# Reordering of the scratch writes, output stores, copy-buffer clears and the tail of the per-window additions across the sync, gpsimd and scalar queues

A Trainium2 kernel in raw Bass, reviewed for correctness before it was run.

## The reference

~~~python
import numpy as np
import jax
import jax.numpy as jnp
def _softmax(x, axis=-1):
    return jax.nn.softmax(x, axis=axis)
def _gelu(x):
    return jax.nn.gelu(x, approximate=True)
def _silu(x):
    return jax.nn.silu(x)
def _sigmoid(x):
    return jax.nn.sigmoid(x)
def _layernorm(x, axis=-1, eps=1e-05):
    m = jnp.mean(x, axis=axis, keepdims=True)
    v = jnp.var(x, axis=axis, keepdims=True)
    return (x - m) / jnp.sqrt(v + eps)
def _scatter_add(tgt, idx, src, axis=0):
    return tgt.at[idx].add(src)
def _segment_sum(src, seg, n):
    return jax.ops.segment_sum(src, seg, n)
kernel_name = 'mk_conv_preact_d2_conv_nchw512_r2_f55387'
def setup_inputs(seed: int=0):
    np.random.seed(seed)
    _w = jnp.asarray
    def _rec_inputs():
        import jax
        import jax.numpy as jnp
        _gk = jax.random.key(seed)
        x = -0.000125 + 0.9999 * jax.random.normal(jax.random.fold_in(_gk, 1), (16, 256, 32, 32), jnp.float32)
        return x
    x = _rec_inputs()
    def _L0_conv_setup():
        import jax, jax.numpy as jnp
        from jax import lax
        import numpy as np
        key = jax.random.key(seed)
        ks = jax.random.split(key, 16)
        N, C, H, W = (16, 256, 32, 32)
        Cm, planes, k = (64, 256, 5)
        s = 0.05
        return {'x': jax.random.normal(ks[0], (N, C, H, W), jnp.float32), 'conv_w': jax.random.normal(ks[1], (Cm, C, 1, 1), jnp.float32) * s, 'conv_b': jax.random.normal(ks[2], (Cm,), jnp.float32) * s, 'conv_k_w': jax.random.normal(ks[3], (1, 2, 1, 1), jnp.float32) * s, 'conv_k_b': jax.random.normal(ks[4], (1,), jnp.float32) * s, 'conv_k2_w': jax.random.normal(ks[5], (1, 2, 1, 1), jnp.float32) * s, 'conv_k2_b': jax.random.normal(ks[6], (1,), jnp.float32) * s, 'conv_kernel_w': jax.random.normal(ks[7], (k * k, 1, 1, 1), jnp.float32) * s, 'conv_kernel_b': jax.random.normal(ks[8], (k * k,), jnp.float32) * s, 'conv_kernel2_w': jax.random.normal(ks[9], (9, 1, 1, 1), jnp.float32) * s, 'conv_kernel2_b': jax.random.normal(ks[10], (9,), jnp.float32) * s, 'adap_bias': jax.random.normal(ks[11], (Cm,), jnp.float32) * s, 'atrous_bias': jax.random.normal(ks[12], (Cm,), jnp.float32) * s, 'fuse_w': jax.random.normal(ks[13], (planes, 2 * Cm, 1, 1), jnp.float32) * s, 'fuse_b': jax.random.normal(ks[14], (planes,), jnp.float32) * s}
    _L0_conv_all = _L0_conv_setup()
    _L0_conv_in = {k: v for k, v in _L0_conv_all.items() if k in ('conv_w', 'conv_b', 'conv_k_w', 'conv_k_b', 'conv_k2_w', 'conv_k2_b', 'conv_kernel_w', 'conv_kernel_b', 'conv_kernel2_w', 'conv_kernel2_b', 'adap_bias', 'atrous_bias', 'fuse_w', 'fuse_b')}
    del _L0_conv_all
    def _L1_conv_setup():
        import jax, jax.numpy as jnp
        import numpy as np
        BLOCK = 8
        HALO = 4
        HEADS = 16
        DIM = 256
        def rel_to_abs(x):
            b, l, m = x.shape
            r = (m + 1) // 2
            x = jnp.pad(x, ((0, 0), (0, 0), (0, 1)))
            flat = x.reshape(b, l * (m + 1))
            flat = jnp.pad(flat, ((0, 0), (0, m - l)))
            return flat.reshape(b, l + 1, m)[:, :l, m - r:]
        def relative_logits_1d(q, rel_k):
            b, H, W, _ = q.shape
            r = (rel_k.shape[0] + 1) // 2
            logits = jnp.einsum('bxyd,rd->bxyr', q, rel_k)
            logits = rel_to_abs(logits.reshape(b * H, W, 2 * r - 1)).reshape(b, H, W, r)
            return jnp.broadcast_to(logits[:, :, None], (b, H, r, W, r))
        def rel_pos_emb(q, rel_h, rel_w, block):
            B, n, d = q.shape
            r = (rel_w.shape[0] + 1) // 2
            qb = q.reshape(B, block, block, d)
            wl = relative_logits_1d(qb, rel_w)
            wl = wl.transpose(0, 1, 3, 2, 4).reshape(B, block * block, r * r)
            hl = relative_logits_1d(qb.transpose(0, 2, 1, 3), rel_h)
            hl = hl.transpose(0, 3, 1, 4, 2).reshape(B, block * block, r * r)
            return wl + hl
        def halo_forward(x, Wq, Wkv, Wout_w, Wout_b, rel_h, rel_w):
            b, c, h, w = x.shape
            block, halo, heads = (BLOCK, HALO, HEADS)
            dh = c // heads
            scale = dh ** (-0.5)
            K = block + 2 * halo
            nbh, nbw = (h // block, w // block)
            nb = nbh * nbw
            q_inp = x.reshape(b, c, nbh, block, nbw, block).transpose(0, 2, 4, 3, 5, 1)
            q_inp = q_inp.reshape(b * nb, block * block, c)
            xp = jnp.pad(x, ((0, 0), (0, 0), (halo, halo), (halo, halo)))
            rows = (jnp.arange(nbh) * block)[:, None] + jnp.arange(K)[None, :]
            cols = (jnp.arange(nbw) * block)[:, None] + jnp.arange(K)[None, :]
            patches = xp[:, :, rows[:, None, :, None], cols[None, :, None, :]]
            kv_inp = patches.transpose(0, 2, 3, 4, 5, 1).reshape(b * nb, K * K, c)
            q = q_inp @ Wq.T
            kv = kv_inp @ Wkv.T
            k, v = jnp.split(kv, 2, axis=-1)
            def split_heads(t):
                B, n, _ = t.shape
                return t.reshape(B, n, heads, dh).transpose(0, 2, 1, 3).reshape(B * heads, n, dh)
            q = split_heads(q) * scale
            k = split_heads(k)
            v = split_heads(v)
            sim = jnp.einsum('bid,bjd->bij', q, k)
            sim = sim + rel_pos_emb(q, rel_h, rel_w, block)
            onesp = jnp.pad(jnp.ones((h, w), x.dtype), ((halo, halo), (halo, halo)))
            mpatch = onesp[rows[:, None, :, None], cols[None, :, None, :]]
            mpatch = mpatch.reshape(nb, K * K) > 0
            mask = jnp.broadcast_to(mpatch[None, :, None, None, :], (b, nb, heads, 1, K * K))
            mask = mask.reshape(b * nb * heads, 1, K * K)
            neg = -jnp.finfo(sim.dtype).max
            sim = jnp.where(mask, neg, sim)
            attn = jax.nn.softmax(sim, axis=-1)
            out = jnp.einsum('bij,bjd->bid', attn, v)
            out = out.reshape(b * nb, heads, block * block, dh).transpose(0, 2, 1, 3)
            out = out.reshape(b * nb, block * block, c)
            out = out @ Wout_w.T + Wout_b
            out = out.reshape(b, nbh, nbw, block, block, c).transpose(0, 5, 1, 3, 2, 4)
            return out.reshape(b, c, h, w)
        key = jax.random.key(seed)
        ks = jax.random.split(key, 7)
        dh = DIM // HEADS
        rel_scale = dh ** (-0.5)
        rel_size = BLOCK + 2 * HALO
        return {'x': jax.random.normal(ks[0], (8, DIM, 40, 40), jnp.float32), 'Wq': jax.random.normal(ks[1], (DIM, DIM), jnp.float32) * 0.02, 'Wkv': jax.random.normal(ks[2], (2 * DIM, DIM), jnp.float32) * 0.02, 'Wout_w': jax.random.normal(ks[3], (DIM, DIM), jnp.float32) * 0.02, 'Wout_b': jnp.zeros((DIM,), jnp.float32), 'rel_h': jax.random.normal(ks[4], (2 * rel_size - 1, dh), jnp.float32) * rel_scale, 'rel_w': jax.random.normal(ks[5], (2 * rel_size - 1, dh), jnp.float32) * rel_scale}
    _L1_conv_all = _L1_conv_setup()
    _L1_conv_in = {k: v for k, v in _L1_conv_all.items() if k in ('Wq', 'Wkv', 'Wout_w', 'Wout_b', 'rel_h', 'rel_w')}
    del _L1_conv_all
    return {'x': x, 'L0_conv_conv_w': _L0_conv_in['conv_w'], 'L0_conv_conv_b': _L0_conv_in['conv_b'], 'L0_conv_conv_k_w': _L0_conv_in['conv_k_w'], 'L0_conv_conv_k_b': _L0_conv_in['conv_k_b'], 'L0_conv_conv_k2_w': _L0_conv_in['conv_k2_w'], 'L0_conv_conv_k2_b': _L0_conv_in['conv_k2_b'], 'L0_conv_conv_kernel_w': _L0_conv_in['conv_kernel_w'], 'L0_conv_conv_kernel_b': _L0_conv_in['conv_kernel_b'], 'L0_conv_conv_kernel2_w': _L0_conv_in['conv_kernel2_w'], 'L0_conv_conv_kernel2_b': _L0_conv_in['conv_kernel2_b'], 'L0_conv_adap_bias': _L0_conv_in['adap_bias'], 'L0_conv_atrous_bias': _L0_conv_in['atrous_bias'], 'L0_conv_fuse_w': _L0_conv_in['fuse_w'], 'L0_conv_fuse_b': _L0_conv_in['fuse_b'], 'L1_conv_Wq': _L1_conv_in['Wq'], 'L1_conv_Wkv': _L1_conv_in['Wkv'], 'L1_conv_Wout_w': _L1_conv_in['Wout_w'], 'L1_conv_Wout_b': _L1_conv_in['Wout_b'], 'L1_conv_rel_h': _L1_conv_in['rel_h'], 'L1_conv_rel_w': _L1_conv_in['rel_w']}
def reference(x, L0_conv_conv_w, L0_conv_conv_b, L0_conv_conv_k_w, L0_conv_conv_k_b, L0_conv_conv_k2_w, L0_conv_conv_k2_b, L0_conv_conv_kernel_w, L0_conv_conv_kernel_b, L0_conv_conv_kernel2_w, L0_conv_conv_kernel2_b, L0_conv_adap_bias, L0_conv_atrous_bias, L0_conv_fuse_w, L0_conv_fuse_b, L1_conv_Wq, L1_conv_Wkv, L1_conv_Wout_w, L1_conv_Wout_b, L1_conv_rel_h, L1_conv_rel_w):
    import jax
    import jax.numpy as jnp
    def _L0_conv_ref(x, conv_w, conv_b, conv_k_w, conv_k_b, conv_k2_w, conv_k2_b, conv_kernel_w, conv_kernel_b, conv_kernel2_w, conv_kernel2_b, adap_bias, atrous_bias, fuse_w, fuse_b):
        import jax, jax.numpy as jnp
        from jax import lax
        import numpy as np
        N, C, H, W = x.shape
        Cm = conv_w.shape[0]
        kk = conv_kernel_w.shape[0]
        k = int(round(kk ** 0.5))
        pad = (k - 1) // 2
        cw = conv_w[:, :, 0, 0]
        f = jax.nn.relu(jnp.einsum('nchw,oc->nohw', x, cw) + conv_b[None, :, None, None])
        g = jax.nn.relu(jnp.einsum('nc,oc->no', x.mean((2, 3)), cw) + conv_b)
        wk = conv_kernel_w[:, 0, 0, 0]
        K_img = g[:, :, None] * wk[None, None, :] + conv_kernel_b[None, None, :]
        K_dom = K_img.mean(0)
        gk = jax.nn.relu(conv_k_w[0, 0, 0, 0] * K_img + conv_k_w[0, 1, 0, 0] * K_dom[None] + conv_k_b[0])
        Wd = gk.reshape(N * Cm, 1, k, k)
        wk2 = conv_kernel2_w[:, 0, 0, 0]
        K2_img = g[:, :, None] * wk2[None, None, :] + conv_kernel2_b[None, None, :]
        K2_dom = K2_img.mean(0)
        gk2 = jax.nn.relu(conv_k2_w[0, 0, 0, 0] * K2_img + conv_k2_w[0, 1, 0, 0] * K2_dom[None] + conv_k2_b[0])
        W2 = gk2.reshape(N * Cm, 1, 3, 3)
        fr = f.reshape(1, N * Cm, H, W)
        y1 = lax.conv_general_dilated(fr, Wd, (1, 1), [(pad, pad), (pad, pad)], feature_group_count=N * Cm)
        y1 = y1.reshape(N, Cm, H, W) + adap_bias[None, :, None, None]
        y2 = lax.conv_general_dilated(fr, W2, (1, 1), [(2, 2), (2, 2)], rhs_dilation=(2, 2), feature_group_count=N * Cm)
        y2 = y2.reshape(N, Cm, H, W) + atrous_bias[None, :, None, None]
        y = jnp.concatenate([y1, y2], axis=1)
        out = jnp.einsum('nchw,oc->nohw', y, fuse_w[:, :, 0, 0]) + fuse_b[None, :, None, None]
        return out
    def _L1_conv_ref(x, Wq, Wkv, Wout_w, Wout_b, rel_h, rel_w):
        import jax, jax.numpy as jnp
        import numpy as np
        BLOCK = 8
        HALO = 4
        HEADS = 16
        DIM = 256
        def rel_to_abs(x):
            b, l, m = x.shape
            r = (m + 1) // 2
            x = jnp.pad(x, ((0, 0), (0, 0), (0, 1)))
            flat = x.reshape(b, l * (m + 1))
            flat = jnp.pad(flat, ((0, 0), (0, m - l)))
            return flat.reshape(b, l + 1, m)[:, :l, m - r:]
        def relative_logits_1d(q, rel_k):
            b, H, W, _ = q.shape
            r = (rel_k.shape[0] + 1) // 2
            logits = jnp.einsum('bxyd,rd->bxyr', q, rel_k)
            logits = rel_to_abs(logits.reshape(b * H, W, 2 * r - 1)).reshape(b, H, W, r)
            return jnp.broadcast_to(logits[:, :, None], (b, H, r, W, r))
        def rel_pos_emb(q, rel_h, rel_w, block):
            B, n, d = q.shape
            r = (rel_w.shape[0] + 1) // 2
            qb = q.reshape(B, block, block, d)
            wl = relative_logits_1d(qb, rel_w)
            wl = wl.transpose(0, 1, 3, 2, 4).reshape(B, block * block, r * r)
            hl = relative_logits_1d(qb.transpose(0, 2, 1, 3), rel_h)
            hl = hl.transpose(0, 3, 1, 4, 2).reshape(B, block * block, r * r)
            return wl + hl
        def halo_forward(x, Wq, Wkv, Wout_w, Wout_b, rel_h, rel_w):
            b, c, h, w = x.shape
            block, halo, heads = (BLOCK, HALO, HEADS)
            dh = c // heads
            scale = dh ** (-0.5)
            K = block + 2 * halo
            nbh, nbw = (h // block, w // block)
            nb = nbh * nbw
            q_inp = x.reshape(b, c, nbh, block, nbw, block).transpose(0, 2, 4, 3, 5, 1)
            q_inp = q_inp.reshape(b * nb, block * block, c)
            xp = jnp.pad(x, ((0, 0), (0, 0), (halo, halo), (halo, halo)))
            rows = (jnp.arange(nbh) * block)[:, None] + jnp.arange(K)[None, :]
            cols = (jnp.arange(nbw) * block)[:, None] + jnp.arange(K)[None, :]
            patches = xp[:, :, rows[:, None, :, None], cols[None, :, None, :]]
            kv_inp = patches.transpose(0, 2, 3, 4, 5, 1).reshape(b * nb, K * K, c)
            q = q_inp @ Wq.T
            kv = kv_inp @ Wkv.T
            k, v = jnp.split(kv, 2, axis=-1)
            def split_heads(t):
                B, n, _ = t.shape
                return t.reshape(B, n, heads, dh).transpose(0, 2, 1, 3).reshape(B * heads, n, dh)
            q = split_heads(q) * scale
            k = split_heads(k)
            v = split_heads(v)
            sim = jnp.einsum('bid,bjd->bij', q, k)
            sim = sim + rel_pos_emb(q, rel_h, rel_w, block)
            onesp = jnp.pad(jnp.ones((h, w), x.dtype), ((halo, halo), (halo, halo)))
            mpatch = onesp[rows[:, None, :, None], cols[None, :, None, :]]
            mpatch = mpatch.reshape(nb, K * K) > 0
            mask = jnp.broadcast_to(mpatch[None, :, None, None, :], (b, nb, heads, 1, K * K))
            mask = mask.reshape(b * nb * heads, 1, K * K)
            neg = -jnp.finfo(sim.dtype).max
            sim = jnp.where(mask, neg, sim)
            attn = jax.nn.softmax(sim, axis=-1)
            out = jnp.einsum('bij,bjd->bid', attn, v)
            out = out.reshape(b * nb, heads, block * block, dh).transpose(0, 2, 1, 3)
            out = out.reshape(b * nb, block * block, c)
            out = out @ Wout_w.T + Wout_b
            out = out.reshape(b, nbh, nbw, block, block, c).transpose(0, 5, 1, 3, 2, 4)
            return out.reshape(b, c, h, w)
        return halo_forward(x, Wq, Wkv, Wout_w, Wout_b, rel_h, rel_w)
    def _gn(v, G=32, eps=1e-05):
        B_, C_, H_, W_ = v.shape
        g = v.reshape(B_, G, C_ // G, H_, W_)
        m = jnp.mean(g, axis=(2, 3, 4), keepdims=True)
        s = jnp.var(g, axis=(2, 3, 4), keepdims=True)
        return ((g - m) / jnp.sqrt(s + eps)).reshape(v.shape)
    def _ln_c(v, eps=1e-06):
        m = jnp.mean(v, axis=1, keepdims=True)
        s = jnp.var(v, axis=1, keepdims=True)
        return (v - m) / jnp.sqrt(s + eps)
    def _ln_t(v, eps=1e-05):
        m = jnp.mean(v, axis=-1, keepdims=True)
        s = jnp.var(v, axis=-1, keepdims=True)
        return (v - m) / jnp.sqrt(s + eps)
    def _to_tokens(v):
        B_, C_, H_, W_ = v.shape
        return v.reshape(B_, C_, H_ * W_).transpose(0, 2, 1)
    def _from_tokens(t, like):
        B_, C_, H_, W_ = like.shape
        return t.transpose(0, 2, 1).reshape(B_, C_, H_, W_)
    x = x + _L0_conv_ref(_gn(x), L0_conv_conv_w, L0_conv_conv_b, L0_conv_conv_k_w, L0_conv_conv_k_b, L0_conv_conv_k2_w, L0_conv_conv_k2_b, L0_conv_conv_kernel_w, L0_conv_conv_kernel_b, L0_conv_conv_kernel2_w, L0_conv_conv_kernel2_b, L0_conv_adap_bias, L0_conv_atrous_bias, L0_conv_fuse_w, L0_conv_fuse_b)
    x = x + _L1_conv_ref(_gn(x), L1_conv_Wq, L1_conv_Wkv, L1_conv_Wout_w, L1_conv_Wout_b, L1_conv_rel_h, L1_conv_rel_w)
    return x
_drawn_inputs = setup_inputs
def setup_inputs(seed=0):
    import zlib
    import numpy as np
    out = dict(_drawn_inputs(seed))
    spreads = {'L1_conv_Wout_b': (0.0, 0.1)}
    factors = {'L0_conv_conv_b': 8.0,
     'L0_conv_conv_k2_w': 8.0,
     'L0_conv_conv_kernel2_w': 8.0,
     'L0_conv_conv_kernel2_b': 8.0,
     'L0_conv_adap_bias': 2.872,
     'L0_conv_atrous_bias': 3.274,
     'L1_conv_Wkv': 8.0,
     'L1_conv_Wout_w': 8.0}
    for name, (base, spread) in spreads.items():
        noise = np.random.default_rng([zlib.crc32(name.encode()), seed]).standard_normal(out[name].shape)
        drawn = base * np.exp(spread * noise) if base else spread * noise
        out[name] = jnp.asarray(drawn.astype(out[name].dtype))
    for name, factor in factors.items():
        out[name] = (out[name] * factor).astype(out[name].dtype)
    return out
~~~

## The kernel before

This version passed the check below.

Parts that the change does not touch are left out, as marked.

~~~python
from contextlib import ExitStack
import numpy as np
import concourse.bass as bass
from concourse import mybir
F32 = mybir.dt.float32
BF16 = mybir.dt.bfloat16
ALU = mybir.AluOpType
ACT = mybir.ActivationFunctionType
AX = mybir.AxisListType
N, C, H, W = 16, 256, 32, 32
HW = H * W
HALF = HW // 2
NC2 = C // 128
CM = 64
GROUP = 8
EPS = 1e-5
BATCH = 4
BATCHES = N // BATCH
LO, HI = slice(0, 64), slice(64, 128)
PITCH = 17
QUADS = 9
PLANE = QUADS * PITCH
SPLIT = 8
FCH = SPLIT * PLANE
IMG = CM * FCH
SET = 16 * PLANE
GROUPS = 16
KROWS = 128
LEAD = 4
RUN = GROUPS * PLANE
COPY = RUN + LEAD
WCOL = 2 * 4 * 2 * 2
WIDE = WCOL * 4
WALL = GROUPS * WIDE
PALL = GROUPS * WCOL
WIN = 16
KEYS = WIN * WIN
IN0, IN1 = 8, 24
MORE, LESS = ((0, 0), (0, 1), (2, 1), (3, 1)), ((0, 0), (2, 1), (3, 1))
ACT_UNITS = [MORE, LESS, LESS, MORE]
XS_BEFORE = [0, 8, 14, 20, 28]
CHAINS = [(0, 4), (4, 8), (8, 12), (12, 14), (14, 16)]
WHOLE = 8
COLS = {}
# ... lines 45 to 49 left out
COLUMNS = _at
def build(nc, x, cw_t, columns, wkv, wout_t, out):
    with ExitStack() as ctx:
        def sb(name, shape, dt=F32):
            return ctx.enter_context(nc.sbuf_tensor(name, shape, dt))
        def pb(name, cols):
            return ctx.enter_context(nc.psum_tensor(name, [128, cols], F32))
        def sem(name):
            return ctx.enter_context(nc.semaphore(name))
        fd = nc.dram_tensor("fd", [N * IMG], F32)
        xs = sb("xs", [128, N * NC2 * HW])
        fc = [sb(f"fc{b}", [128, COPY]) for b in range(2)]
        reg = sb("reg", [128, 3072 + WALL + 96])
        yt = reg[:, 0:1024]
# ... lines 64 to 69 left out
        junkt = sb("junkt", [128, 1024])
        wsc = [junkt[:, 512 * b:512 * (b + 1)].rearrange("p (c j m) -> p c j m", c=NC2, j=BATCH) for b in range(2)]
        junk = [junkt[:, 512 * b:512 * (b + 1)].bitcast(BF16) for b in range(2)]
        junkl = [wa[:, 512 * b:512 * (b + 1)].bitcast(BF16) for b in range(2)]
# ... lines 74 to 91 left out
        gm = small(NC2 * N).rearrange("p (c n) -> p c n", c=NC2)
        bst = small(24 * BATCH).rearrange("p (j c h s) -> p j c h s", j=BATCH, c=NC2, h=2)
        gin = [small(16).rearrange("p (j c s) -> p j c s", j=BATCH, c=NC2) for _ in range(2)]
        gflat = small(16)
        gout = gflat.rearrange("p (j c s) -> p j c s", j=BATCH, c=NC2)
        vareps, rstds = small(8), [small(8) for _ in range(2)]
        gmr = small(8).rearrange("p (c j) -> p c j", c=NC2)
# ... lines 99 to 102 left out
        nwb, nwk, nwk4 = small(NC2), small(NC2), small(NC2)
        minus_half = small(NC2 * BATCH)
        epsc = small(1)
        raw = small(NC2 * N)
        acch = small(2)
        accq = small(2 * NC2 * N).rearrange("p (e m) -> p e m", e=2)
        vec = small(4 * NC2 * N).rearrange("p (n c w) -> p n c w", n=N, c=NC2)
        bs = sb("bs", [128, 8 * NC2 * 9])
        l1 = cwt[:, :]
        mean4, l1v, e2, l1r = (l1[:, 8 * k:8 * k + 8] for k in range(4))
        w1 = l1[:, 32:80].rearrange("p (m a b) -> p m a b", a=2, b=3)
        cen = l1[:, 80:112].rearrange("p (m w) -> p m w", w=4)
        gnw = [l1[:, 112 + 32 * b:144 + 32 * b].rearrange("p (c j w) -> p c j w", c=NC2, j=BATCH) for b in range(2)]
        pt0, pt12 = pb("pt0", HALF), pb("pt12", HW)
        pt = [pt0[:, :], pt12[:, 0:HALF], pt12[:, HALF:HW]]
        pf = [pb(f"pf{c}", HW) for c in range(NC2)]
        fbank = [pf[0], pf[1], pt12, pf[0], pf[1], pt12, pf[1], pf[0]]
        px = pb("px", HALF)
        s_const, s_cw = sem("const_loaded"), sem("conv_w_loaded")
        s_x = [sem(f"x_loaded{n}") for n in range(N)]
        s_attw = sem("attention_weights_loaded")
        s_fw = [sem(f"f_written{n}") for n in range(N)]
        s_cp = [sem(f"copies_landed{b}") for b in range(2)]
        s_store = sem("stored")
        s_dve, s_pool = sem("dve_step"), sem("pool_step")
        s_zero = sem("pads_zeroed")
        s_fcz = sem("copy_buffers_zeroed")
        s_xs = sem("x_sums_ready")
        s_gin, s_gout = sem("channel_stats_ready"), sem("group_stats_done")
        s_var, s_rstd = sem("variance_ready"), sem("rstd_ready")
        s_gmr, s_gm = sem("shift_ready"), sem("pixel_means_ready")
        s_wsc, s_pbias = sem("scaled_weights_ready"), sem("shift_product_done")
        s_fbias, s_fmm, s_fev = sem("f_bias_ready"), sem("f_products_done"), sem("f_stored")
        s_atm, s_at = sem("attention_product_done"), sem("attention_matrix_ready")
        s_gmm, s_fb = sem("g_product_done"), sem("fusion_bias_ready")
        s_sx, s_smm, s_sv = sem("masked_scales_ready"), sem("scales_spread"), sem("scales_ready")
        s_p0, s_w0 = sem("first_taps_computed"), sem("first_taps_ready")
        s_pre, s_w = sem("taps_computed"), sem("taps_ready")
        s_tap, s_t1, s_y2 = sem("half_tapped"), sem("half_transposed"), sem("y_ready")
        s_fuse, s_add = sem("channels_fused"), sem("x1_ready")
        s_sq, s_bs = sem("squares_ready"), sem("block_sums_ready")
        s_acc, s_l1g, s_l1e = sem("channel_sums_ready"), sem("x1_group_sums_done"), sem("x1_group_stats_ready")
        s_gnw, s_vec, s_vev = sem("window_means_ready"), sem("inner_vectors_done"), sem("inner_vectors_ready")
        s_inner, s_innerd = sem("inner_blocks_added"), sem("inner_blocks_added_by_vector")
        def plane(n, c):
            return xs[:, (n * NC2 + c) * HW:(n * NC2 + c + 1) * HW]
        def image(ap):
            return ap.rearrange("p (r c) -> p r c", c=W)
        def inner_part(engine, n, c):
            img = image(plane(n, c))
            for b in range(2):
                rows = img[:, IN0 + 8 * b:IN0 + 8 * b + 8, IN0:IN1].rearrange("p r (b c) -> p r b c", b=2)
                add = vec[:, n, c, 2 * b:2 * b + 2].unsqueeze(1).unsqueeze(3)
                ins = engine.tensor_tensor(rows, rows, add.to_broadcast([128, 8, 2, 8]), ALU.add)
            return ins
        def wgroup(n, g, r):
            return wbuf[n % 2][0:KROWS, g * WIDE + r * 64:g * WIDE + (r + 1) * 64]
        def wchannel(n, c4):
            cols = wbuf[n % 2][0:KROWS, :].rearrange("p (k t o c) -> p k t o c", t=2, o=16, c=2)
            return cols[:, :, c4 // 2, :, c4 % 2]
        def taps_of(n):
            return pre[n % 2][0:KROWS, :].rearrange("p (k o) -> p k o", o=16)
        x_v = x.rearrange("n (c p) h w -> p (n c) (h w)", p=128)
        out_v = out.rearrange("n (c p) h w -> p (n c) (h w)", p=128)
        block = ctx.enter_context(nc.Block())
        @block.sync
        def _(sp):
            for n in range(N):
                sp.dma_start(xs[:, n * NC2 * HW:(n + 1) * NC2 * HW].rearrange("p (c f) -> p c f", c=NC2),
                             x_v[:, n * NC2:(n + 1) * NC2, :]).then_inc(s_x[n], 16)
            sp.dma_start(wv.rearrange("p (k c) -> p k c", k=2),
                         wkv[C:2 * C, :].rearrange("(k p) c -> p k c", p=128)).then_inc(s_attw, 16)
            sp.dma_start(wot.rearrange("p (k o) -> p k o", k=2),
                         wout_t.rearrange("(k p) o -> p k o", p=128)).then_inc(s_attw, 16)
            def write_f(n):
                sp.wait_ge(s_fev, n // 2 + 1)
                m = 64 * (n % 2)
                sp.dma_start(bass.AP(fd, n * IMG, [[PLANE, CM], [CM * PLANE, SPLIT], [1, PLANE]]),
                             slots[n // 2][m:m + CM, :].rearrange("p (h f) -> p h f", h=SPLIT)).then_inc(s_fw[n], 16)
            def copies(n):
                sp.wait_ge(s_fw[n], 16)
                if n >= 2:
                    sp.wait_ge(s_tap, 2 * (n - 2) + 2)
                for k in range(3):
                    sp.dma_start(fc[n % 2][k:k + 125:4, LEAD - k:LEAD - k + RUN],
                                 bass.AP(fd, n * IMG, [[SET, 32], [1, RUN]])).then_inc(s_cp[n % 2], 16)
            def store_rows(n, r0, r1):
                src = xs[:, n * NC2 * HW:(n + 1) * NC2 * HW].rearrange("p (c f) -> p c f", c=NC2)
                sp.dma_start(out_v[:, n * NC2:(n + 1) * NC2, r0 * W:r1 * W],
                             src[:, :, r0 * W:r1 * W]).then_inc(s_store, 16)
            def outer(n):
                sp.wait_ge(s_add, 2 * n + 2 + (n == N - 1))
                store_rows(n, 0, IN0)
                store_rows(n, IN1, H)
            def whole(n):
                sp.wait_ge(s_inner, n + 1)
                store_rows(n, 0, H)
            def inner_rows(n):
                sp.wait_ge(s_inner, n + 1)
                store_rows(n, IN0, IN1)
            for n in range(4):
                write_f(n)
            sp.wait_ge(s_fcz, 2)
            copies(0)
            copies(1)
            for n in range(4, 14):
                write_f(n)
            for n in range(N):
                if n + 2 < N:
                    copies(n + 2)
                if n == 0:
                    write_f(14)
                    write_f(15)
                if 6 <= n < 14:
                    whole(n - 6)
                if n in (12, 13):
                    outer(n - 4)
                if n == 14:
                    inner_rows(8)
                    inner_rows(9)
                    outer(12)
                if n == 15:
                    whole(10)
                    whole(11)
                    outer(13)
            outer(14)
            outer(15)
            inner_rows(12)
            inner_rows(13)
            sp.wait_ge(s_innerd, 2)
            store_rows(15, IN0, IN1)
            sp.wait_ge(s_inner, 16)
            store_rows(14, IN0, IN1)
            sp.wait_ge(s_store, 16 * (10 + 3 * 6))
        @block.gpsimd
        def _(pool):
            steps = [0]
            def link(ins):
                steps[0] += 1
                ins.then_inc(s_pool, 1)
                pool.wait_ge(s_pool, steps[0])
            pool.memset(minus_half, -0.5)
            for b in range(2):
                pool.memset(fc[b][:, :], 0.0).then_inc(s_fcz, 1)
            link(pool.memset(epsc, EPS))
            pool.memset(reg[:, 0:3 * FCH], 0.0).then_inc(s_zero, 1)
            pool.memset(own[:, :], 0.0).then_inc(s_zero, 1)
            def power(k):
                pool.wait_ge(s_var, k + 1)
                pool.tensor_tensor(rstds[k % 2], vareps, minus_half, ALU.pow).then_inc(s_rstd, 1)
            def scaled_weights(k):
                pool.wait_ge(s_rstd, k + 1)
                if k == BATCHES - 1:
                    pool.wait_ge(s_gm, BATCHES)
                if k == 0:
                    pool.wait_ge(s_cw, 16)
                if k >= 2:
                    pool.wait_ge(s_fmm, 2 * (k - 1))
                r = rstds[k % 2].rearrange("p (j c) -> p j c", c=NC2)
                pool.tensor_tensor(wsc[k % 2], cw[:, :, 0:CM].unsqueeze(2).to_broadcast([128, NC2, BATCH, CM]),
                                   r.rearrange("p j c -> p c j").unsqueeze(3).to_broadcast([128, NC2, BATCH, CM]),
                                   ALU.mult).then_inc(s_wsc, 1)
            for k in range(BATCHES):
                power(k)
                scaled_weights(k)
            pool.wait_ge(s_w0, 2)
            def taps(n):
                if n == 1:
                    pool.wait_ge(s_sv, 1)
                if n == 2:
                    pool.wait_ge(s_sv, 2)
                    pool.wait_ge(s_w0, 2)
                if n >= 3:
                    pool.wait_ge(s_w, n - 2)
                dst = pre[n % 2][0:KROWS, :].rearrange("p (g k v) -> p g k v", g=GROUPS, v=2)
                scale = sv[0:KROWS, n * 32:(n + 1) * 32].rearrange("p (g v) -> p g v", v=2)
                link(pool.tensor_tensor(dst, wkc.rearrange("p (k v) -> p k v", v=2).unsqueeze(1).to_broadcast(
                    [KROWS, GROUPS, 16, 2]), scale.unsqueeze(2).to_broadcast([KROWS, GROUPS, 16, 2]), ALU.mult))
                flat = pre[n % 2][0:KROWS, :].rearrange("p (g k) -> p g k", g=GROUPS)
                pool.tensor_tensor(flat, flat, dk.unsqueeze(1).to_broadcast([KROWS, GROUPS, WCOL]),
                                   ALU.add).then_inc(s_pre, 1)
            def channel_sums(k):
                i0, i1 = CHAINS[k]
                cols = slice(NC2 * i0, NC2 * i1)
                pool.wait_ge(s_add, 2 * i1)
                pool.tensor_tensor(accq[:, 0, cols].rearrange("p (n c) -> p n c", c=NC2),
                                   raw[:, cols].rearrange("p (n c) -> p n c", c=NC2),
                                   nwk.unsqueeze(1).to_broadcast([128, i1 - i0, NC2]), ALU.add).then_inc(s_acc, 1)
            def window_sums(k):
                i0, i1 = CHAINS[k]
                m = NC2 * (i1 - i0)
                cols = slice(NC2 * i0, NC2 * i1)
                pool.wait_ge(s_bs, 2 * i1)
                if k:
                    pool.wait_ge(s_gnw, k)
                b9 = bs[:, 9 * (cols.start % 16):9 * (cols.start % 16 + m)].rearrange("p (m a b) -> p m a b", a=3, b=3)
                link(pool.tensor_tensor(w1[:, 0:m], b9[:, :, 0:2, :], b9[:, :, 1:3, :], ALU.add))
                c4 = cen[:, 0:m].rearrange("p m (a b) -> p m a b", a=2)
                link(pool.tensor_tensor(c4, w1[:, 0:m, :, 0:2], w1[:, 0:m, :, 1:3], ALU.add))
                c3 = cen[:, 0:m].rearrange("p (j c) w -> p j c w", c=NC2)
                link(pool.tensor_tensor(c3, c3, nwk4.unsqueeze(1).unsqueeze(3).to_broadcast(
                    [128, i1 - i0, NC2, 4]), ALU.add))
            def window_means(k):
                i0, i1 = CHAINS[k]
                m = NC2 * (i1 - i0)
                pool.wait_ge(s_l1e, k + 1)
                link(pool.tensor_tensor(l1v[:, 0:m], e2[:, 0:m], l1v[:, 0:m], ALU.subtract))
                link(pool.tensor_tensor(l1r[:, 0:m], l1v[:, 0:m], minus_half[:, 0:m], ALU.pow))
                link(pool.tensor_tensor(cen[:, 0:m], cen[:, 0:m], mean4[:, 0:m].unsqueeze(2).to_broadcast([128, m, 4]),
                                        ALU.subtract))
                if k >= 2:
                    pool.wait_ge(s_vec, k - 1)
                js = slice(0, i1 - i0)
                pool.tensor_tensor(gnw[k % 2].rearrange("p c j w -> p j c w")[:, js],
                                   cen[:, 0:m].rearrange("p (j c) w -> p j c w", c=NC2),
                                   l1r[:, 0:m].rearrange("p (j c) -> p j c", c=NC2).unsqueeze(3).to_broadcast(
                                       [128, i1 - i0, NC2, 4]), ALU.mult).then_inc(s_gnw, 1)
            def inner(n):
                for k, (i0, i1) in enumerate(CHAINS):
                    if n == i0:
                        pool.wait_ge(s_vev, k + 1)
                inner_part(pool, n, 0)
                inner_part(pool, n, 1).then_inc(s_inner, 1)
            taps(1)
            for n in range(N):
                if 2 <= n + 2 < N:
                    taps(n + 2)
                for k, when in ((0, 5), (1, 9), (2, 13), (3, 15)):
                    if n == when:
                        channel_sums(k)
                        window_sums(k)
                        window_means(k)
                if 6 <= n < 14:
                    inner(n - 6)
                if n in (14, 15):
                    inner(8 + 2 * (n - 14))
                    inner(9 + 2 * (n - 14))
            inner(12)
            inner(13)
            pool.wait_ge(s_var, 5)
            pool.tensor_tensor(l1r[:, 0:4], l1v[:, 0:4], minus_half[:, 0:4], ALU.pow).then_inc(s_rstd, 1)
            pool.wait_ge(s_vev, 5)
            inner_part(pool, 14, 1).then_inc(s_inner, 1)
        @block.scalar
        def _(act):
            act.dma_start(cst[:, :], columns).then_inc(s_const, 16)
            act.dma_start(cw, cw_t.rearrange("(c p) m -> p c m", p=128)).then_inc(s_cw, 16)
            def x_sums(k, u):
                j, c = ACT_UNITS[k][u]
                n = k * BATCH + j
                act.wait_ge(s_x[n], 16)
                if k >= 2 and u == 0:
                    act.wait_ge(s_gout, k - 1)
                for e, (func, scale, dst) in enumerate(((ACT.Copy, 1.0 / HW, mv[:, n, c, 0:1]),
                                                        (ACT.Square, HW ** -0.5, gin[k % 2][:, j, c, 1:2]))):
                    m = XS_BEFORE[k] + 2 * u + e
                    if m >= 2:
                        act.wait_ge(s_xs, m - 1)
                    act.activation(junkl[m % 2], plane(n, c), func, scale=scale, accum_out=dst).then_inc(s_xs, 1)
            def store_f(q):
                k, p = q // 2, q % 2
                act.wait_ge(s_fmm, q + 1)
                act.wait_ge(s_fbias, 2 * (k + 1))
                if q == 0:
                    act.wait_ge(s_zero, 2)
                bias = fbias[:, 2 * (k % 2) + p:2 * (k % 2) + p + 1]
                src = fbank[q][:, :].rearrange("p (a b u s) -> p b s a u", b=4, u=16, s=2)
                dst = slots[q].rearrange("p (h s k w) -> p h s k w", h=4, s=2, w=PITCH)
                for col in range(2):
                    act.activation(dst[:, 2:4, col, 0:8, 1:17], src[:, 0:2, col], ACT.Relu, bias=bias)
                    ins = act.activation(dst[:, 0:2, col, 1:9, 1:17], src[:, 2:4, col], ACT.Relu, bias=bias)
                ins.then_inc(s_fev, 1)
            def taps(n):
                act.wait_ge(s_pre, n)
                if n == 1:
                    act.wait_ge(s_fw[4], 16)
                    act.wait_ge(s_fw[5], 16)
                    act.wait_ge(s_smm, 2)
                if n >= 2:
                    act.wait_ge(s_tap, 2 * (n - 2) + 2)
                for c4 in range(4):
                    ins = act.activation(wchannel(n, c4), taps_of(n), ACT.Relu, scale=mask4[:, c4:c4 + 1])
                ins.then_inc(s_w, 1)
            def squares(n):
                for c in range(NC2):
                    m = NC2 * n + c
                    act.wait_ge(s_add, m + 1)
                    if m >= 2:
                        act.wait_ge(s_sq, m - 1)
                    if m == NC2 * N - 1:
                        for h, total in enumerate((accq[:, 1, m:m + 1], acch[:, 1:2])):
                            act.wait_ge(s_add, m + 1 + h)
                            cols = slice(h * HALF, (h + 1) * HALF)
                            act.activation(junk[m % 2][:, cols], plane(n, c)[:, cols], ACT.Square, bias=nwb[:, c:c + 1],
                                           accum_out=total).then_inc(s_sq, 1)
                        return
                    act.activation(junk[m % 2], plane(n, c), ACT.Square, bias=nwb[:, c:c + 1],
                                   accum_out=accq[:, 1, m:m + 1]).then_inc(s_sq, 1)
            def group_stats(k):
                m = NC2 * (CHAINS[k][1] - CHAINS[k][0])
                act.wait_ge(s_l1g, k + 1)
                if k:
                    act.wait_ge(s_gnw, k)
                act.activation(mean4[:, 0:m], px[:, 0:m], ACT.Copy, scale=KEYS / HW)
                act.activation(l1v[:, 0:m], px[:, 0:m], ACT.Square, scale=1.0 / HW)
                act.activation(e2[:, 0:m], px[:, 8:8 + m], ACT.Identity, scale=1.0 / HW,
                               bias=epsc).then_inc(s_l1e, 1)
            def inner_vectors(k):
                i0, i1 = CHAINS[k]
                act.wait_ge(s_vec, k + 1)
                src = px[:, 64:96].rearrange("p (c j w) -> p c j w", c=NC2, j=BATCH)[:, :, 0:i1 - i0]
                act.activation(vec[:, i0:i1].rearrange("p n c w -> p c n w"), src, ACT.Copy).then_inc(s_vev, 1)
            for u in range(4):
                x_sums(0, u)
            for u in range(3):
                x_sums(1, u)
            store_f(0)
            x_sums(2, 0)
            store_f(1)
            x_sums(2, 1)
            x_sums(2, 2)
            for u in range(4):
                x_sums(3, u)
            for q in range(2, 5):
                store_f(q)
            act.wait_ge(s_atm, 1)
            act.activation(at[:, :], pf[0][:, 0:HALF], ACT.Copy, scale=1.0 / KEYS).then_inc(s_at, 1)
            act.wait_ge(s_p0, 1)
            for c4 in (3,):
                ins = act.activation(wchannel(0, c4), taps_of(0), ACT.Relu, scale=mask4[:, c4:c4 + 1])
            ins.then_inc(s_w0, 1)
            store_f(5)
            store_f(6)
            taps(1)
            store_f(7)
            for n in range(1, N):
                if n + 1 < N:
                    taps(n + 1)
                for k, when in ((0, 5), (1, 9), (2, 13), (3, 15)):
                    if n == when:
                        group_stats(k)
                    if n == when + 1:
                        inner_vectors(k)
                squares(n - 1)
            inner_vectors(3)
            squares(N - 1)
            group_stats(4)
            inner_vectors(4)
            act.wait_ge(s_vev, 5)
            for b in range(4):
                block = image(plane(14, 0))[:, IN0 + 8 * (b // 2):IN0 + 8 * (b // 2) + 8, IN0 + 8 * (b % 2):IN0 + 8 * (b % 2) + 8]
                ins = act.activation(block, block, ACT.Identity, bias=vec[:, 14, 0, b:b + 1])
            ins.then_inc(s_inner, 1)
        @block.vector
        def _(dve):
            steps = [0]
            def link(ins):
                steps[0] += 1
                ins.then_inc(s_dve, 1)
                dve.wait_ge(s_dve, steps[0])
            def x_stats(k, units):
                for j, c in units:
                    n = k * BATCH + j
                    dve.wait_ge(s_x[n], 16)
                    for h in range(2):
                        ins = dve.bn_stats(bst[:, j, c, h, :], plane(n, c)[:, h * HALF:(h + 1) * HALF])
                link(ins)
                for j, c in units:
                    ins = dve.bn_aggr(mv[:, k * BATCH + j, c, :], bst[:, j, c, :, :].rearrange("p h s -> p (h s)"))
                link(ins)
            def group_sums(k):
                m = mv[:, k * BATCH:(k + 1) * BATCH, :, :]
                g = gin[k % 2]
                parts = ((slice(1, 4), 0), (slice(1, 2) if ACT_UNITS[k] is MORE else slice(0, 2), 1))
                for js, c in parts:
                    ins = dve.tensor_tensor(g[:, js, c, 1], m[:, js, c, 0], m[:, js, c, 0], ALU.mult)
                link(ins)
                for js, c in parts:
                    ins = dve.tensor_tensor(g[:, js, c, 1], g[:, js, c, 1], m[:, js, c, 1], ALU.add)
                link(ins)
                dve.wait_ge(s_xs, XS_BEFORE[k + 1])
                dve.tensor_copy(g[:, :, :, 0], m[:, :, :, 0]).then_inc(s_gin, 1)
            def variance(k):
                dve.wait_ge(s_gout, k + 1)
                v = vareps.rearrange("p (j c) -> p j c", c=NC2)
                link(dve.tensor_copy(gflat, px[:, 0:16]))
                link(dve.tensor_tensor(v, gout[:, :, :, 0], gout[:, :, :, 0], ALU.mult))
                link(dve.tensor_tensor(v, gout[:, :, :, 1], v, ALU.subtract))
                dve.tensor_scalar(vareps, vareps, EPS, None, ALU.add).then_inc(s_var, 1)
            def scale(k):
                dve.wait_ge(s_rstd, k + 1)
                r = rstds[k % 2].rearrange("p (j c) -> p j c", c=NC2)
                dve.tensor_tensor(gmr.rearrange("p c j -> p j c"), gout[:, :, :, 0], r, ALU.mult).then_inc(s_gmr, 1)
                g = gm[:, :, k * BATCH:(k + 1) * BATCH]
                m = mv[:, k * BATCH:(k + 1) * BATCH, :, 0].rearrange("p j c -> p c j")
                link(dve.tensor_tensor(g, m, r.rearrange("p j c -> p c j"), ALU.mult))
                dve.wait_ge(s_gmr, k + 1)
                dve.tensor_tensor(g, g, gmr, ALU.subtract).then_inc(s_gm, 1)
            def f_bias(k):
                dve.wait_ge(s_pbias, k + 1)
                if k >= 2:
                    dve.wait_ge(s_fev, 2 * (k - 1))
                f = fbias[:, 2 * (k % 2):2 * (k % 2) + 2]
                for parts, first in ((LO, 0), (HI, 1)):
                    dve.tensor_scalar(f[parts, :], pt0[parts, first:4:2], -1.0, cb[parts, :],
                                      ALU.mult, ALU.add).then_inc(s_fbias, 1)
            def constants():
                dve.wait_ge(s_const, 16)
                dve.wait_ge(s_cw, 16)
                dve.tensor_scalar(nwb, wb, -1.0, None, ALU.mult)
                dve.tensor_scalar(nwk, wb, -float(HW), None, ALU.mult)
                dve.tensor_scalar(nwk4, wb, -float(KEYS), None, ALU.mult)
                link(dve.tensor_tensor(fb, fb, wb, ALU.add))
                for v in range(2):
                    dve.tensor_scalar(kmean[:, v:v + 1], mixv[:, 3 * v + 1:3 * v + 2], 1.0 / N, None, ALU.mult)
                    ins = dve.tensor_tensor(kab[:, v:v + 1], mixv[:, 3 * v:3 * v + 1], mixv[:, 3 * v + 1:3 * v + 2], ALU.add)
                link(ins)
                for v in range(2):
                    ins = dve.tensor_scalar(dk[:, v::2], onc[:, v::2], mixv[0:KROWS, 3 * v + 2:3 * v + 3], None, ALU.mult)
                link(ins)
                for v in range(2):
                    ins = dve.scalar_tensor_tensor(out=dk[:, v::2], in0=bkc[:, v::2], scalar=kab[0:KROWS, v:v + 1],
                                                   in1=dk[:, v::2], op0=ALU.mult, op1=ALU.add)
# ... lines 526 to 540 left out
            dve.wait_ge(s_gmm, 1)
            link(dve.tensor_scalar(gall, px[:, 64:64 + N], cb, 0.0, ALU.add, ALU.max))
            link(dve.reduce_sum(gsum, gall, AX.X))
            link(dve.tensor_scalar(kdom, kmean, gsum, None, ALU.mult))
# ... lines 545 to 553 left out
            dve.wait_ge(s_smm, 1)
            dve.tensor_copy(sv[0:KROWS, 0:64], px[0:KROWS, 0:64]).then_inc(s_sv, 1)
            dve.wait_ge(s_sv, 1)
            dst = pre[0][0:KROWS, :].rearrange("p (g k v) -> p g k v", g=GROUPS, v=2)
# ... lines 558 to 580 left out
            def order_image(n):
# ... lines 582 to 585 left out
                else:
                    dve.wait_ge(s_fuse, 2 * (n - 2) + 2)
                src = yt.rearrange("p (s k q m) -> p k q s m", s=8, k=4, m=4)
                dst = y2[n % 2].rearrange("p (k a r u s) -> p k r s a u", k=4, a=2, r=4, s=2)
                for k in range(4):
                    ins = dve.transpose(dst[:, k], src[:, k])
                ins.then_inc(s_y2, 1)
            def add(n, c):
# ... lines 594 to 597 left out
            def block_sums(n, c):
                m = NC2 * n + c
                dve.wait_ge(s_add, m + 1)
                src = image(plane(n, c))[:, 4:28, 4:28].rearrange("p (a r) (b c) -> p a b r c", a=3, b=3)
                if n >= 8:
                    dve.wait_ge(s_gnw, 1 if n < 12 else 2)
                dve.reduce_sum(bs[:, 9 * (m % 16):9 * (m % 16) + 9].rearrange("p (a b) -> p a b", a=3), src, AX.XY).then_inc(s_bs, 1)
            for n in range(N):
                transpose_half(n, 0)
# ... lines 607 to 622 left out
            dve.wait_ge(s_add, last + 2)
            cols = slice(NC2 * CHAINS[-1][0], NC2 * N)
            dve.tensor_tensor(accq[:, 0, cols].rearrange("p (n c) -> p n c", c=NC2),
                              raw[:, cols].rearrange("p (n c) -> p n c", c=NC2),
# ... lines 627 to 642 left out
            dve.wait_ge(s_rstd, 5)
            dve.wait_ge(s_vec, 3)
            dve.tensor_tensor(gnw[0].rearrange("p c j w -> p j c w")[:, 0:2], c3,
                              l1r[:, 0:4].rearrange("p (j c) -> p j c", c=NC2).unsqueeze(3).to_broadcast(
                                  [128, 2, NC2, 4]), ALU.mult).then_inc(s_gnw, 1)
            dve.wait_ge(s_vev, 5)
            inner_part(dve, 15, 0).then_inc(s_innerd, 1)
            inner_part(dve, 15, 1).then_inc(s_innerd, 1)
        @block.tensor
        def _(pe):
            pe.wait_ge(s_const, 16)
            pe.wait_ge(s_cw, 16)
            def groups(k):
                pe.wait_ge(s_gin, k + 1)
                pe.matmul(px[:, 0:16], gmat, gin[k % 2].rearrange("p j c s -> p (j c s)"),
                          start=True, stop=True).then_inc(s_gout, 1)
            def shifts(k):
# ... lines 660 to 702 left out
            for c in range(NC2):
                mm = pe.matmul(px[:, 64:64 + N], cw[:, c, :], gm[:, c, :], start=(c == 0), stop=(c == NC2 - 1))
            mm.then_inc(s_gmm, 1)
            shifts(3)
# ... lines 707 to 709 left out
            flat = reg[0:64, 4696:5208]
            pe.matmul(px[0:KROWS, 0:64], sel, flat[:, 0:64], start=True, stop=True).then_inc(s_smm, 1)
            f_pair(5, (1,))
            pe.wait_ge(s_sx, 2)
# ... lines 714 to 716 left out
            def taps(n, h):
# ... lines 718 to 729 left out
                for s in range(4):
                    for r in range(2):
                        for j in range(2):
                            g = 8 * h + 2 * s + j
                            o = LEAD + g * PLANE + r * PITCH
                            rhs = fc[n % 2][0:KROWS, o:o + 8 * PITCH].rearrange("p (k w) -> p k w", w=PITCH)[:, :, 0:16]
                            mm = pe.matmul(pt[i % 3][64 * j:64 * j + 64, 128 * s:128 * s + 128], wgroup(n, g, r), rhs,
                                           start=(r == 0), stop=(r == 1), tile_position=(0, 64 * j))
# ... lines 738 to 751 left out
            def group_product(k):
                i0, i1 = CHAINS[k]
                pe.wait_ge(s_acc, k + 1)
                pe.wait_ge(s_sq, 2 * i1 + (i1 == N))
                if k:
                    pe.wait_ge(s_vev, k)
                m = NC2 * (i1 - i0)
                dst = px[:, 0:16].rearrange("p (e m) -> p e m", e=2)
                mm = pe.matmul(dst[:, :, 0:m], gmat, accq[:, :, NC2 * i0:NC2 * i1], start=True, stop=i1 < N)
                if i1 == N:
                    mm = pe.matmul(dst[:, :, m - 1:m], gmat, acch.unsqueeze(2), start=False, stop=True)
                mm.then_inc(s_l1g, 1)
            def attention(k):
                pe.wait_ge(s_gnw, k + 1)
                size = 4 * (CHAINS[k][1] - CHAINS[k][0])
                for o in range(NC2):
                    for c in range(NC2):
                        src = gnw[k % 2].rearrange("p c j w -> p c (j w)")[:, c, 0:size]
                        mm = pe.matmul(px[:, 64 + 16 * o:64 + 16 * o + size], at[:, C * c + 128 * o:C * c + 128 * (o + 1)],
                                       src, start=(c == 0), stop=(c == NC2 - 1))
                mm.then_inc(s_vec, 1)
            for n in range(N):
                taps(n, 0)
# ... lines 775 to 788 left out
def kernel(**inputs):
# ... lines 790 to 827 left out
    parts = {"gmat": group_mean, "fw": fw_t, "sel": sel, "mask16": mask16, "wk": wk.reshape(128, -1),
             "bk": bk.reshape(128, -1), "on": on.reshape(128, -1), "mask4": mask4, "mix": np.tile(mix, (128, 1)),
# ... lines 830 to 840 left out
    args = [nc.dram_tensor(k, v.shape, mybir.dt.from_np(v.dtype), kind="ExternalInput").ap()
            for k, v in arrays.items()]
    out = nc.dram_tensor("out_dram", (N, C, H, W), F32, kind="ExternalOutput").ap()
# ... lines 844 to 846 left out
~~~

## The change

The change shortens the head and tail of the kernel without altering its arithmetic. The f planes of images 10 to 15 are written to DRAM scratch between copies. The two copy buffers are cleared after the first scaled weights instead of ahead of them, and outer rows of images 8 to 13 are stored two images behind the tap loop. At the end, the last chain's rstd power on gpsimd moves ahead of the additions for image 13, and the scalar engine takes chain 3's vectors between the two square passes of image 15.

~~~diff
--- before.py
+++ after.py
@@ -204,47 +204,40 @@
                 write_f(n)
             sp.wait_ge(s_fcz, 2)
             copies(0)
             copies(1)
-            for n in range(4, 14):
+            for n in range(4, 10):
                 write_f(n)
             for n in range(N):
                 if n + 2 < N:
                     copies(n + 2)
-                if n == 0:
-                    write_f(14)
-                    write_f(15)
+                if 1 <= n < 4:
+                    write_f(8 + 2 * n)
+                    write_f(9 + 2 * n)
                 if 6 <= n < 14:
                     whole(n - 6)
-                if n in (12, 13):
-                    outer(n - 4)
-                if n == 14:
-                    inner_rows(8)
-                    inner_rows(9)
-                    outer(12)
-                if n == 15:
-                    whole(10)
-                    whole(11)
-                    outer(13)
+                if 10 <= n:
+                    outer(n - 2)
+                if n >= 14:
+                    inner_rows(2 * n - 20)
+                    inner_rows(2 * n - 19)
             outer(14)
             outer(15)
             inner_rows(12)
             inner_rows(13)
             sp.wait_ge(s_innerd, 2)
             store_rows(15, IN0, IN1)
             sp.wait_ge(s_inner, 16)
             store_rows(14, IN0, IN1)
-            sp.wait_ge(s_store, 16 * (10 + 3 * 6))
+            sp.wait_ge(s_store, 16 * (8 + 3 * 8))
         @block.gpsimd
         def _(pool):
             steps = [0]
             def link(ins):
                 steps[0] += 1
                 ins.then_inc(s_pool, 1)
                 pool.wait_ge(s_pool, steps[0])
             pool.memset(minus_half, -0.5)
-            for b in range(2):
-                pool.memset(fc[b][:, :], 0.0).then_inc(s_fcz, 1)
             link(pool.memset(epsc, EPS))
             pool.memset(reg[:, 0:3 * FCH], 0.0).then_inc(s_zero, 1)
             pool.memset(own[:, :], 0.0).then_inc(s_zero, 1)
             def power(k):
@@ -264,8 +257,10 @@
                                    ALU.mult).then_inc(s_wsc, 1)
             for k in range(BATCHES):
                 power(k)
                 scaled_weights(k)
+                if k < 2:
+                    pool.memset(fc[k][:, :], 0.0).then_inc(s_fcz, 1)
             pool.wait_ge(s_w0, 2)
             def taps(n):
                 if n == 1:
                     pool.wait_ge(s_sv, 1)
@@ -337,11 +332,11 @@
                 if n in (14, 15):
                     inner(8 + 2 * (n - 14))
                     inner(9 + 2 * (n - 14))
             inner(12)
-            inner(13)
             pool.wait_ge(s_var, 5)
             pool.tensor_tensor(l1r[:, 0:4], l1v[:, 0:4], minus_half[:, 0:4], ALU.pow).then_inc(s_rstd, 1)
+            inner(13)
             pool.wait_ge(s_vev, 5)
             inner_part(pool, 14, 1).then_inc(s_inner, 1)
         @block.scalar
         def _(act):
@@ -382,15 +377,21 @@
                     act.wait_ge(s_tap, 2 * (n - 2) + 2)
                 for c4 in range(4):
                     ins = act.activation(wchannel(n, c4), taps_of(n), ACT.Relu, scale=mask4[:, c4:c4 + 1])
                 ins.then_inc(s_w, 1)
+            def inner_vectors(k):
+                i0, i1 = CHAINS[k]
+                act.wait_ge(s_vec, k + 1)
+                src = px[:, 64:96].rearrange("p (c j w) -> p c j w", c=NC2, j=BATCH)[:, :, 0:i1 - i0]
+                act.activation(vec[:, i0:i1].rearrange("p n c w -> p c n w"), src, ACT.Copy).then_inc(s_vev, 1)
             def squares(n):
                 for c in range(NC2):
                     m = NC2 * n + c
                     act.wait_ge(s_add, m + 1)
                     if m >= 2:
                         act.wait_ge(s_sq, m - 1)
                     if m == NC2 * N - 1:
+                        inner_vectors(3)
                         for h, total in enumerate((accq[:, 1, m:m + 1], acch[:, 1:2])):
                             act.wait_ge(s_add, m + 1 + h)
                             cols = slice(h * HALF, (h + 1) * HALF)
                             act.activation(junk[m % 2][:, cols], plane(n, c)[:, cols], ACT.Square, bias=nwb[:, c:c + 1],
@@ -406,13 +407,8 @@
                 act.activation(mean4[:, 0:m], px[:, 0:m], ACT.Copy, scale=KEYS / HW)
                 act.activation(l1v[:, 0:m], px[:, 0:m], ACT.Square, scale=1.0 / HW)
                 act.activation(e2[:, 0:m], px[:, 8:8 + m], ACT.Identity, scale=1.0 / HW,
                                bias=epsc).then_inc(s_l1e, 1)
-            def inner_vectors(k):
-                i0, i1 = CHAINS[k]
-                act.wait_ge(s_vec, k + 1)
-                src = px[:, 64:96].rearrange("p (c j w) -> p c j w", c=NC2, j=BATCH)[:, :, 0:i1 - i0]
-                act.activation(vec[:, i0:i1].rearrange("p n c w -> p c n w"), src, ACT.Copy).then_inc(s_vev, 1)
             for u in range(4):
                 x_sums(0, u)
             for u in range(3):
                 x_sums(1, u)
@@ -443,9 +439,8 @@
                         group_stats(k)
                     if n == when + 1:
                         inner_vectors(k)
                 squares(n - 1)
-            inner_vectors(3)
             squares(N - 1)
             group_stats(4)
             inner_vectors(4)
             act.wait_ge(s_vev, 5)
~~~

## The check

The check is the build for the chip, then a run in the instruction-level simulator with its race detector on. The run must end, and the outputs must be finite and agree with the reference within bounds. The ways it can end:

A. it passes
B. a data race: two accesses to the same memory (SBUF, PSUM or DRAM) that nothing orders, a PSUM bank conflict among them
C. a semaphore race: a wait that different increments can meet, or an increment or clear that is not ordered with a wait and can change what the wait sees
D. deadlock or hang: instructions wait on each other for ever, whether the build finds the cycle, the simulator stops, or the run times out
E. NaN or inf turns up in an output or on the way
F. wrong values: finite, but they differ from the reference by more than the check allows
G. a read of memory that was never written or still holds another tile's data, or an access out of bounds
H. the build refuses the kernel: no space, an operand or instruction that the hardware rules do not allow, or a check of the builder such as low-precision accumulation
I. the chip stops the program with an error

## The review, before the run

**Store counts.** `whole(0..7)` issues 8 stores and `outer(8..15)` issues 16. Inner rows of images 8 to 15 add 8, which makes 32. The final wait is `16 * (8 + 3 * 8)`, also 32 transfers, so it is safe. Outer rows 0–7 and 24–31 do not overlap the inner rows 8–23 that are written later.

**Scratch writes.** `write_f(10..15)` now follow `copies(3)`, `copies(4)` and `copies(5)`, which wait for `s_tap` 4, 6 and 8. `copies(10)` is issued only at n = 8, so every `s_fw` it needs was requested long before. The visible reuse of a slot, `act.wait_ge(s_fw[4], 16)` and `s_fw[5]`, concerns images still written before the loop. No visible code needs `s_fw[10..15]` early. `store_f` has no reuse wait, so the slots must be distinct.

**Copy-buffer clears.** `fc[0]` and `fc[1]` are cleared after `scaled_weights(0)` and `(1)`. Neither step depends on a copy. `sp.wait_ge(s_fcz, 2)` still precedes `copies(0)`, so there is neither a cycle nor an unwritten read.

**Earlier outer stores.** At sync trip n, `copies(n + 2)` is issued before `outer(n - 2)` waits for `s_add`. PE therefore already has the data it needs to finish image n - 2, and no cycle appears.

**`inner_vectors(3)` inside `squares(15)`.** It now waits for `s_vec` 4 after `s_add` 32. The additions of image 15 do not visibly need `s_vev` 4. `group_product(4)` needs both `s_vev` 4 and `s_sq` 33, and both come later on ACT. The `px` read stays ahead of the next PE write through `pe.wait_ge(s_vev, k)`.

**Early pow on gpsimd.** `l1r` was last read by `window_means(3)`. `s_var` 5 follows `group_stats(4)`, which waits for `s_gnw` 4, so the overwrite is ordered.

**`s_inner` at the tail (least trusted).** Two engines increment it. Pool adds one for each of images 0 to 13, then one for `inner_part(pool, 14, 1)`. ACT adds one after its four blocks of image 14, channel half 0. Sync's `inner_rows(13)` waits for `s_inner >= 14` and takes that to mean image 13 is complete.

Before the change this held. ACT's increment needs `s_vev` 5, hence `s_vec` 5, hence `s_gnw` 5, hence DVE's `dve.wait_ge(s_rstd, 5)`. The pow that gives `s_rstd` 5 came after `inner(13)` in Pool's queue, so ACT's increment could only be number 15 or 16.

Now the pow comes first and `inner(13)` follows it. After `inner(12)` the count is 13. Two independent paths then lead to the 14th increment:

- Pool runs the four adds of `inner(13)` and increments.
- DVE writes `gnw[0]`, PE runs `attention(4)`, ACT runs `inner_vectors(4)` and four Identity activations, and ACT increments.

Nothing on the second path waits for `inner(13)`. Pool's own `pool.wait_ge(s_vev, 5)` comes after `inner(13)` and does not hold ACT back. Sync's other waits at that point (`s_add`, and `s_inner` 13) do not cover image 13 either.

So `s_inner >= 14` can be met by 13 Pool increments plus ACT's. Sync would then store rows 8–23 of image 13 while Pool is still adding to them. Both paths are a handful of short instructions, so timing gives no firm order. If Pool happens to win, the values are right but the wait remains ambiguous, which a race detector should report. The last wait, `s_inner` 16, is the full total and is unambiguous. `inner_rows(12)` is also safe, because `inner(12)` still precedes the pow.

A repair would give ACT's part its own semaphore, or keep `inner(13)` ahead of the pow.

Numerics, shapes and build rules are unchanged.

A 11%, B 9%, C 74%, D 3%, E 0.5%, F 1%, G 1%, H 0.3%, I 0.2%.

Forecast: C

## The result

The version failed with a semaphore race.

~~~text
SemaphoreRace: Activation (I-821) increments semaphore 178:inner_blocks_added from 14 to 15 and is not ordered after SP (I-232)'s wait for it >= 14, which can be met by Pool (I-463) (incremented it to 14) and also by this update: on hardware the wait may pass after either.
~~~

## The repair

A later version passed the same check. Against the failing version:

~~~diff
--- before.py
+++ after.py
@@ -137,18 +137,19 @@
         s_gmm, s_fb = sem("g_product_done"), sem("fusion_bias_ready")
         s_sx, s_smm, s_sv = sem("masked_scales_ready"), sem("scales_spread"), sem("scales_ready")
         s_p0, s_w0 = sem("first_taps_computed"), sem("first_taps_ready")
         s_pre, s_w = sem("taps_computed"), sem("taps_ready")
         s_tap, s_t1, s_y2 = sem("half_tapped"), sem("half_transposed"), sem("y_ready")
         s_fuse, s_add = sem("channels_fused"), sem("x1_ready")
         s_sq, s_bs = sem("squares_ready"), sem("block_sums_ready")
         s_acc, s_l1g, s_l1e = sem("channel_sums_ready"), sem("x1_group_sums_done"), sem("x1_group_stats_ready")
         s_gnw, s_vec, s_vev = sem("window_means_ready"), sem("inner_vectors_done"), sem("inner_vectors_ready")
+        s_innera = sem("inner_blocks_added_by_scalar")
         s_inner, s_innerd = sem("inner_blocks_added"), sem("inner_blocks_added_by_vector")
         def plane(n, c):
             return xs[:, (n * NC2 + c) * HW:(n * NC2 + c + 1) * HW]
         def image(ap):
             return ap.rearrange("p (r c) -> p r c", c=W)
         def inner_part(engine, n, c):
             img = image(plane(n, c))
             for b in range(2):
                 rows = img[:, IN0 + 8 * b:IN0 + 8 * b + 8, IN0:IN1].rearrange("p r (b c) -> p r b c", b=2)
@@ -220,19 +221,20 @@
                 if n >= 14:
                     inner_rows(2 * n - 20)
                     inner_rows(2 * n - 19)
             outer(14)
             outer(15)
             inner_rows(12)
             inner_rows(13)
             sp.wait_ge(s_innerd, 2)
             store_rows(15, IN0, IN1)
-            sp.wait_ge(s_inner, 16)
+            sp.wait_ge(s_inner, 15)
+            sp.wait_ge(s_innera, 1)
             store_rows(14, IN0, IN1)
             sp.wait_ge(s_store, 16 * (8 + 3 * 8))
         @block.gpsimd
         def _(pool):
             steps = [0]
             def link(ins):
                 steps[0] += 1
                 ins.then_inc(s_pool, 1)
                 pool.wait_ge(s_pool, steps[0])
@@ -441,19 +443,19 @@
                         inner_vectors(k)
                 squares(n - 1)
             squares(N - 1)
             group_stats(4)
             inner_vectors(4)
             act.wait_ge(s_vev, 5)
             for b in range(4):
                 block = image(plane(14, 0))[:, IN0 + 8 * (b // 2):IN0 + 8 * (b // 2) + 8, IN0 + 8 * (b % 2):IN0 + 8 * (b % 2) + 8]
                 ins = act.activation(block, block, ACT.Identity, bias=vec[:, 14, 0, b:b + 1])
-            ins.then_inc(s_inner, 1)
+            ins.then_inc(s_innera, 1)
         @block.vector
         def _(dve):
             steps = [0]
             def link(ins):
                 steps[0] += 1
                 ins.then_inc(s_dve, 1)
                 dve.wait_ge(s_dve, steps[0])
             def x_stats(k, units):
                 for j, c in units:
~~~

## Which parts matter

Each of these was run through the same check:

- only the part of the repair at lines 146 to 146 (from `s_inner, s_innerd = sem("inner_blocks_added"), sem("inner_blocks_added`) of the failing version: failed with a semaphore race, as before
- the repair without its part at lines 229 to 229 (from `sp.wait_ge(s_inner, 16)`) of the failing version: deadlocked ("DeadlockException: Deadlock detected! / simulate(): machine quiescent with 5 timeline(s) still parked — deadlock: /   core 0 I-2294: parked on SemWait { wait: SyncWait { sync_type: semaphore, id: 97, ant_name: Some("barrier_Pool_Activation_PE_DVE_SP_release"), wait_mode: sem_ge_imm, wait_value: Some(1), wait_reg: None }, receive_overhead_ns: 4 }")
- the repair without its part at lines 450 to 450 (from `ins.then_inc(s_inner, 1)`) of the failing version: failed with a semaphore race, as before

## Why

**The fault.** The semaphore `s_inner` (`inner_blocks_added`) has two incrementing engines. Pool adds one for each image 0 to 13 and one more after `inner_part(pool, 14, 1)`, which makes 15. The scalar engine adds one with `ins.then_inc(s_inner, 1)` after its four blocks of image 14, which makes 16.

Sync's `inner_rows(13)` runs `sp.wait_ge(s_inner, n + 1)`, a wait for 14, and then stores rows 8 to 23 of image 13. It is the only wait on `s_inner` for 14 in sync's code, so it is the wait that the tool names. Its meaning depends on Pool's increment for `inner(13)` being among the first 14.

**What ordered it before.** Reading the chain backwards from ACT's increment:

1. ACT waits for `s_vev` 5, which `inner_vectors(4)` raises after `s_vec` 5.
2. PE raises `s_vec` to 5 in `attention(4)`, after `pe.wait_ge(s_gnw, k + 1)`, a wait for 5.
3. DVE raises `s_gnw` to 5 after `dve.wait_ge(s_rstd, 5)`.
4. Pool raises `s_rstd` to 5 with the final `ALU.pow`, which stood after `inner(13)`.

ACT's increment therefore could not come before Pool's 14th.

**What the change did.** It moved `inner(13)` behind that pow. Once the pow is done, Pool's adds for image 13 and the DVE, PE and ACT chain run with nothing between them. Pool's `pool.wait_ge(s_vev, 5)` stands after `inner(13)` and holds only Pool.

With `s_inner` at 13, either engine can make it 14. In the simulated run Pool did ("incremented it to 14") and ACT went "from 14 to 15". The detector objects because ACT's update is not ordered after the wait and could have met it.

**The repair.** It gives ACT's part its own semaphore.

- `s_innera = sem("inner_blocks_added_by_scalar")` only declares it. That line alone failed with the same race.
- `ins.then_inc(s_innera, 1)` takes ACT off `s_inner`. The repair without it failed with a semaphore race as before, so this line removes the fault.
- `sp.wait_ge(s_inner, 15)` with `sp.wait_ge(s_innera, 1)` follows from that. Without it the final wait still asks for 16 while Pool supplies only 15. That run deadlocked, and the code accounts for it: sync can never pass. The one parked wait printed is on a barrier release, so the printed text does not itself name the wait for 16.

This is a cure and does not merely silence the check. Pool alone now increments `s_inner`, in its own code order, so 14 means that `inner(13)` has completed. The store of image 14 still waits for both contributors. The early pow is kept.

**What is unrelated.** The passing version keeps the moved scratch writes, the reordered stores, the later clears of `fc` and the moved `inner_vectors(3)`. None of them needed repair.

**What is not settled.** No run isolates the moved pow. That it broke the order rests on the chain above and on the earlier version passing with the shared semaphore. Putting `inner(13)` back ahead of the pow while keeping the rest should also restore the order; not run.

## On a chip

Harm is possible: if ACT's increment arrives first, sync's DMA can store rows 8 to 23 of image 13 while Pool is still adding to them, and the output can be silently wrong there. This rests on the code and on the Trainium skill's "Trainium Architecture — The Big Picture", which says the engines run in parallel and synchronise only through semaphores. In the simulated run Pool incremented first, and nothing shown says how often ACT would win on hardware.

## The review in hindsight

The review named the right letter and the right wait. The deciding step was to ask, for a semaphore with two incrementing engines, what had kept ACT's contribution last. It traced `s_vev` 5, `s_vec` 5, `s_gnw` 5 and `s_rstd` 5 back to the pow and saw that `inner(13)` no longer preceded it. Counting 13 after `inner(12)` then showed that either engine could make the 14. The tool's message names the same wait value and the same two engines.

It also allowed for Pool winning, with right values and a wait that stays ambiguous. In the simulated run Pool did increment first and the wait was reported as ambiguous; no output values are shown for that run. Of its two proposed repairs, a separate semaphore is the one that later passed; it did not mention that the final wait for 16 must then be split, and the run without that part deadlocked. Its closure of the other hunks agrees with the passing version, which keeps them.

## What to carry to other kernels

When two engines increment one semaphore, check for each wait below the full total whether its meaning relies on some order between them; that order may run through other engines and other semaphores. When an instruction that signals another engine is moved earlier in its queue, list what it now overtakes and check whether any wait relied on that work being done first. Giving each engine its own semaphore removes the dependence on the order between the engines, but every wait on the old total must be recounted in the same edit: here, leaving the old count in place ended in a deadlock.
